# A change to a kernel

A Trainium2 kernel in Tile for eight cores. Each change is traced through the code before it is run; then its result is given, and at the end why.

## The inputs

From the reference program:

~~~python
kernel_name = 'mk_conv_preact_d1_conv_nchw512_015b0d'
_drawn_inputs = setup_float32
def setup_float32(seed: int = 0):
    np.random.seed(seed)
    _w = jnp.asarray
    def _rec_inputs():
        import jax
        import jax.numpy as jnp
        _gk = jax.random.key(0)
        x = -0.0001732 + 1 * jax.random.normal(jax.random.fold_in(_gk, 1), (4, 512, 48, 48), jnp.float32)
        return x
    x = _rec_inputs()
    def _L0_conv_setup():
        import jax, jax.numpy as jnp
        import numpy as np
        HEADS = 8
        key = jax.random.key(0)
        ks = jax.random.split(key, 6)
        b, c, w, h = (4, 512, 48, 48)
        qc, vc = (512, 512)
        s = 1.0 / np.sqrt(c)
        return {'x': jax.random.normal(ks[0], (b, c, w, h), dtype=jnp.float32), 'Wq': jax.random.normal(ks[1], (qc, c), dtype=jnp.float32) * s, 'Wk': jax.random.normal(ks[2], (qc, c), dtype=jnp.float32) * s, 'Wv': jax.random.normal(ks[3], (vc, c), dtype=jnp.float32) * s, 'Wsc': jax.random.normal(ks[4], (vc, c), dtype=jnp.float32) * s, 'gamma': jax.random.normal(ks[5], (1, vc, 1, 1), dtype=jnp.float32)}
    _L0_conv_all = _L0_conv_setup()
    _L0_conv_in = {k: v for k, v in _L0_conv_all.items() if k in ('Wq', 'Wk', 'Wv', 'Wsc', 'gamma', )}
    del _L0_conv_all
    return {
        "x": x,
        "L0_conv_Wq": _L0_conv_in["Wq"],
        "L0_conv_Wk": _L0_conv_in["Wk"],
        "L0_conv_Wv": _L0_conv_in["Wv"],
        "L0_conv_Wsc": _L0_conv_in["Wsc"],
        "L0_conv_gamma": _L0_conv_in["gamma"],
    }
def setup_float32(seed=0):
    import zlib
    import numpy as np
    out = dict(_drawn_inputs(seed))
    spreads = {}
    factors = {}
    for name, (base, spread) in spreads.items():
        noise = np.random.default_rng([zlib.crc32(name.encode()), seed]).standard_normal(out[name].shape)
        drawn = base * np.exp(spread * noise) if base else spread * noise
        out[name] = jnp.asarray(drawn.astype(out[name].dtype))
    for name, factor in factors.items():
        out[name] = (out[name] * factor).astype(out[name].dtype)
    return out
def setup_inputs():
    return {k: jnp.asarray(v).astype(jnp.bfloat16) for k, v in setup_float32(0).items()}
~~~

## The kernel

This version passes the check below.

~~~python
from concourse import mybir
import concourse.bass as bass
from concourse.masks import make_identity
BF = mybir.dt.bfloat16
F32 = mybir.dt.float32
AF = mybir.ActivationFunctionType
ALU = mybir.AluOpType
ET = mybir.EngineType
N = 2304
C = 512
NB = N // 128
KC = 512
CHUNKS = [[(i * 256, 256, (0, 1)) for i in range(9)],
          [(i * 256, 256, (0, 1)) for i in range(8)] + [(2048, 256, (1,)), (2048, 256, (0,))]]
LAST = (1, 9)
BACKLOG = 18
GSTEPS = 5.0
PTB = 36
REC_LO, REC_HI = 1e-30, 1e25
EPS = 1e-5
def input_shard_spec():
    return {
        "x": (("core_a", "core_b"), None, None, None),
        "L0_conv_Wq": ("hbm", None),
        "L0_conv_Wk": ("hbm", None),
        "L0_conv_Wv": ("hbm", None),
        "L0_conv_Wsc": ("hbm", None),
        "L0_conv_gamma": (None, "hbm", None, None),
    }
def kernel(tc, ins, outs):
    nc = tc.nc
    x = ins["x"][:, :, :, :].rearrange("b c h w -> (b c) (h w)")
    wd = [ins["L0_conv_" + w] for w in ("Wq", "Wk", "Wv", "Wsc")]
    gam = ins["L0_conv_gamma"][:, :, :, :].rearrange("a (o p) h w -> p (a o h w)", p=128)
    outv = outs[0][:, :, :, :].rearrange("b (hh pr p) h w -> pr p (b hh) (h w)", hh=2, pr=2, p=128)
    from contextlib import ExitStack
    with ExitStack() as es:
        const = es.enter_context(tc.sbuf_pool(name="const", bufs=1))
        big = es.enter_context(tc.sbuf_pool(name="big", bufs=1))
        small = es.enter_context(tc.sbuf_pool(name="small", bufs=1))
        ptp = es.enter_context(tc.sbuf_pool(name="ptp", bufs=PTB))
        work = es.enter_context(tc.sbuf_pool(name="work", bufs=2))
        rcvp = es.enter_context(tc.sbuf_pool(name="rcvp", bufs=1))
        sps = es.enter_context(tc.psum_pool(name="sps", bufs=2))
        mps = es.enter_context(tc.psum_pool(name="mps", bufs=1))
        xs = [big.tile([128, N], BF, name=f"x{c}") for c in range(4)]
        wr = [[big.tile([128, C], BF, name=f"wr{i}{p}") for p in range(2)] for i in range(2)]
        wr2 = [big.tile([128, 2, C], BF, name=f"wr{i}") for i in (2, 3)]
        wr += [[t[:, p] for p in range(2)] for t in wr2]
        gm = small.tile([128, 2], BF, name="gm")
        def load_x(c, lo=0, hi=N):
            nc.sync.dma_start(out=xs[c][:, lo:hi], in_=x[c * 128:(c + 1) * 128, lo:hi])
        def load_w(i, p):
            nc.sync.dma_start(out=wr[i][p][:], in_=wd[i][p * 128:(p + 1) * 128, :])
        PIECES = [(0, 512, 1152), (1152, 1664, N)]
        for c in range(4):
            for lo, mid, hi in PIECES:
                load_x(c, lo, hi)
        load_w(0, 0)
        load_w(1, 0)
        nc.sync.dma_start(out=wr2[0][:], in_=wd[2].rearrange("(p r) c -> r p c", p=2))
        with nc.allow_non_contiguous_dma(reason="256 gammas"):
            nc.sync.dma_start(out=gm[:], in_=gam)
        load_w(0, 1)
        load_w(1, 1)
        nc.sync.dma_start(out=wr2[1][:], in_=wd[3].rearrange("(p r) c -> r p c", p=2))
        pid = nc.sync.partition_id()
        xown = big.tile([128, 2, N], BF, name="xown")
        nc.sync.dma_start(out=xown[:], in_=x[bass.ds((pid % 2) * 256, 256), :].rearrange("(o p) n -> p o n", p=128))
        one = const.tile([128, 1], F32, name="one")
        nc.vector.memset(one[:], 1.0)
        epst = const.tile([128, 1], F32, name="epst")
        nc.vector.memset(epst[:], EPS)
        dummy = small.tile([128, 2], F32, name="dummy")
        nc.scalar.activation(dummy[:, 0:1], one[:], AF.Sqrt)
        ident = const.tile([128, 128], BF, name="ident")
        make_identity(nc, ident[:])
        ND = 1024
        G = const.tile([128, 128], F32, name="G")
        Gd = const.tile([128, 128], F32, name="Gd")
        for g_, val in ((G, 1.0 / (16 * N)), (Gd, ND / (16.0 * N))):
            nc.gpsimd.memset(g_[:], val)
            for sgn in (1, -1):
                nc.gpsimd.affine_select(
                    out=g_[:], in_=g_[:], compare_op=ALU.is_ge, fill=0.0,
                    base=0 if sgn == 1 else 15, pattern=[[-16 * sgn, 8], [0, 16]], channel_multiplier=sgn)
        va = big.tile([128, NB, 4, 65], BF, name="va")
        nc.gpsimd.memset(va[:, :, :, 64:65], 1.0)
        wqk = big.tile([128, 2, 4, 256], BF, name="wqk")
        wts = [wqk[:, 0], wqk[:, 1]] + [big.tile([128, 4, 256], BF, name=f"wts{i}") for i in (2, 3)]
        rstd = small.tile([128, 4], F32, name="rstd")
        nm = small.tile([128, 4, 2], BF, name="nm")
        qall = big.tile([128, 2, N], BF, name="qall")
        kall = big.tile([128, 2, N], BF, name="kall")
        qs = [qall[:, p] for p in range(2)]
        ks = [kall[:, p] for p in range(2)]
        qx = big.tile([128, 256], BF, name="qx")
        def transpose_weight(i, p, ps):
            for c in range(4):
                nc.tensor.transpose(ps[:, c, :], wr[i][p][:, c * 128:(c + 1) * 128], ident[:])
        def scale_weight(i, p, ps, c, eng=None):
            nc.vector.tensor_scalar(wts[i][:, c, p * 128:(p + 1) * 128], ps[:, c, :], rstd[:, c:c + 1], None, ALU.mult)
        wqk_ps = mps.tile([128, 2, 4, 128], BF, name="wqkps", tag="mX")
        foldt = mps.tile([128, 128], F32, name="foldt", tag="mY")
        gpst = sps.tile([128, 2, 512], F32, name="gps", tag="S")
        gps = gpst[:, 0, :]
        fold = [foldt[:], gpst[:, 1, 0:128]]
        q_first = mps.tile([128, 512], F32, name="qf", tag="a0")
        k_first = mps.tile([128, 512], F32, name="kf", tag="a1")
        knt = sps.tile([128, 2, 512], F32, name="kn", tag="S")
        k_next = knt[:, 0, :]
        spare = big.tile([128, 2560], BF, name="spare")
        junk = [spare[:, i * 1280:(i + 1) * 1280] for i in range(2)]
        kx = spare[:, 0:N]
        sa = [small.tile([128, 4, 2], F32, name=f"sa{i}") for i in range(2)]
        nc.gpsimd.memset(sa[0][:], 0.0)
        bn = [small.tile([128, 2, 6], F32, name=f"bn{c}") for c in range(4)]
        mv = small.tile([128, 4, 2], F32, name="mv")
        def square_sums(c, i):
            lo, mid, hi = PIECES[i]
            nc.scalar.activation(junk[0][:, 0:hi - mid], xs[c][:, mid:hi], AF.Square, accum_out=sa[i][:, c, 1:2])
        def fold_sums(c, i):
            lo, mid, hi = PIECES[i]
            for a in range(mid, hi, 128):
                nc.tensor.matmul(fold[(c + 1) % 2], ident[:], xs[c][:, a:a + 128], start=(i == 0 and a == mid), stop=(hi == N),
                                 skip_group_check=True)
        def read_fold(c):
            nc.scalar.activation(junk[1][:, 0:128], fold[(c + 1) % 2], AF.Identity, accum_out=sa[1][:, c, 0:1])
        def bstat(c, i, lo):
            nc.vector.bn_stats(bn[c][:, i, :], xs[c][:, lo:lo + 512])
        def aggr(c, step):
            m = mv[:, c, :]
            if step == 0:
                nc.vector.bn_aggr(m, bn[c][:].rearrange("p a b -> p (a b)"))
                return
            nc.vector.scalar_tensor_tensor(m[:, 1:2], m[:, 0:1], m[:, 0:1], m[:, 1:2], ALU.mult, ALU.add)
        msq = small.tile([128, 4], F32, name="msq")
        var = small.tile([128, 4], F32, name="var")
        sd = small.tile([128, 4], F32, name="sd")
        A, B = ((a, b, t[:, k, 0:2 * (b - a)].rearrange("p (c two) -> p c two", two=2))
                for a, b, t, k in ((0, 2, gpst, 0), (2, 4, knt, 1)))
        def group_sums(part):
            a, b, out = part
            for g_, t in ((G, sa[0]), (Gd, mv), (G, sa[1])):
                nc.tensor.matmul(out.rearrange("p c two -> p (c two)"), g_[:], t[:, a:b, :].rearrange("p c two -> p (c two)"),
                                 start=(t is sa[0]), stop=(t is sa[1]), skip_group_check=True)
        def means(part, *steps):
            a, b, m = part
            if 0 in steps or not steps:
                nc.vector.tensor_scalar(nm[:, a:b, 0], m[:, :, 0], -1.0, None, ALU.mult)
            if 1 in steps or not steps:
                nc.vector.scalar_tensor_tensor(nm[:, a:b, 1], m[:, :, 0], -1.0, nm[:, a:b, 0], ALU.mult, ALU.subtract)
        def scale_dve(c, a, b):
            nc.vector.tensor_scalar(wqk[:, a:b, c, 0:128], wqk_ps[:, a:b, c, :], rstd[:, c:c + 1], None, ALU.mult)
        def project(c):
            kw = dict(start=(c == 0), stop=(c == 3), skip_group_check=True)
            def bias(c):
                for i in range(2):
                    nc.tensor.matmul(gps[:, 16:17], wts[0][:, c, 0:128], nm[:, c, i:i + 1],
                                     start=(c == 0 and i == 0), stop=(c == 3 and i == 1), skip_group_check=True)
            if c == 3:
                bias(3)
            nc.tensor.matmul(q_first[:, 0:256], wts[0][:, c, 0:128], xs[c][:, 0:256], **kw)
            nc.tensor.matmul(k_first[:, 0:256], wts[1][:, c, 0:128], xs[c][:, 0:256], **kw)
            if c < 3:
                bias(c)
        bo = small.tile([128, 2], F32, name="bo")
        bq = small.tile([128, 2], F32, name="bq")
        gmf = small.tile([128, 2], F32, name="gmf")
        nc.gpsimd.tensor_copy(gmf[:], gm[:])
        for p in range(2):
            nc.gpsimd.tensor_scalar(wr[2][p][:], wr[2][p][:], gmf[:, p:p + 1], 1.0, ALU.mult, ALU.mult)
        def warm(w, n):
            for i in range(n):
                nc.tensor.matmul(k_first[:, 0:w], ident[:], xs[0][:, 0:w], start=True, stop=True, skip_group_check=True)
        with tc.manual_schedule(engines={ET.PE, ET.Activation, ET.DVE}):
            for c in range(4):
                for i, (lo, mid, hi) in enumerate(PIECES):
                    bstat(c, i, lo)
                    square_sums(c, i)
                    fold_sums(c, i)
                    if c < 2 or (c, i) == (2, 0):
                        warm(128, 3)
                    if (c, i) == (2, 1):
                        group_sums(A)
                    if c and i == 0:
                        aggr(c - 1, 0)
                        aggr(c - 1, 1)
                        if c == 3:
                            nc.scalar.activation(msq[:, 0:2], A[2][:, :, 0], AF.Square)
                        read_fold(c - 1)
            nc.vector.tensor_tensor(var[:, 0:2], A[2][:, :, 1], msq[:, 0:2], ALU.max)
            aggr(3, 0)
            nc.vector.tensor_tensor(var[:, 0:2], var[:, 0:2], msq[:, 0:2], ALU.subtract)
            aggr(3, 1)
            read_fold(3)
            nc.scalar.activation(sd[:, 0:2], var[:, 0:2], AF.Sqrt, bias=epst[:])
            means(A)
            nc.vector.reciprocal(rstd[:, 0:2], sd[:, 0:2])
            transpose_weight(0, 0, wqk_ps[:, 0])
            warm(128, 2)
            transpose_weight(1, 0, wqk_ps[:, 1])
            group_sums(B)
            warm(128, 3)
            scale_dve(0, 0, 2)
            nc.scalar.activation(msq[:, 2:4], B[2][:, :, 0], AF.Square)
            nc.vector.tensor_tensor(var[:, 2:4], B[2][:, :, 1], msq[:, 2:4], ALU.max)
            scale_dve(1, 0, 2)
            nc.vector.tensor_tensor(var[:, 2:4], var[:, 2:4], msq[:, 2:4], ALU.subtract)
            means(B)
            nc.scalar.activation(sd[:, 2:4], var[:, 2:4], AF.Sqrt, bias=epst[:])
            nc.scalar.activation(dummy[:, 1:2], one[:], AF.Exp)
            nc.vector.reciprocal(rstd[:, 2:4], sd[:, 2:4])
            scale_dve(2, 0, 1)
            scale_dve(2, 1, 2)
            scale_dve(3, 0, 2)
            project(0)
            project(1)
            for i in range(5):
                nc.tensor.matmul(foldt[:], ident[:], xs[0][:, 0:128], start=True, stop=True, skip_group_check=True)
            project(2)
            project(3)
            for c in range(4):
                nc.tensor.matmul(k_next[:, 0:256], wts[1][:, c, 0:128], xs[c][:, 256:512], start=(c == 0), stop=(c == 3),
                                 skip_group_check=True)
            nc.scalar.copy(ks[0][:, 0:256], k_first[:, 0:256])
            nc.vector.tensor_scalar(qs[0][:, 0:256], q_first[:, 0:256], gps[:, 16:17], None, ALU.add)
            nc.scalar.copy(ks[0][:, 256:512], k_next[:, 0:256])
            nc.vector.tensor_copy(bq[:, 0:1], gps[:, 16:17])
        class Group:
            def __init__(self, units, finish):
                self.units, self.finish = units, finish
        def acc_group(tags, shape, pieces, finish):
            state = {}
            def open_():
                state["t"] = [mps.tile(shape, F32, name="g" + tg, tag=tg) for tg in tags]
            units = []
            for i, (osl, lh, rh, st_) in enumerate(pieces):
                def unit(i=i, osl=osl, lh=lh, rh=rh, st_=st_):
                    if i == 0:
                        open_()
                    for half in range(2):
                        nc.tensor.matmul(osl(state["t"][half], half), lh(half), rh(half),
                                         start=st_, stop=True, skip_group_check=True)
                units.append(unit)
            return Group(units, lambda: finish(state["t"]))
        hs = lambda h: slice(h * 64, h * 64 + 64)
        def qk_group(which, p, lo, w, tags):
            dst = (qs, ks)[which][p]
            wt = wts[which]
            pieces = [(lambda t, h: t[:, 0:w],
                       lambda h, c=c: wt[hs(h), c, p * 128:(p + 1) * 128],
                       lambda h, c=c: xs[c][hs(h), lo:lo + w], c == 0) for c in range(4)]
            def finish(t):
                tmp = work.tile([128, 512], F32, name="ptmp")
                if which == 0:
                    nc.vector.tensor_scalar(tmp[:, 0:w], t[0][:, 0:w], bq[:, p:p + 1], None, ALU.add)
                else:
                    nc.vector.tensor_copy(tmp[:, 0:w], t[0][:, 0:w])
                nc.vector.tensor_tensor(dst[:, lo:lo + w], t[1][:, 0:w], tmp[:, 0:w], ALU.add)
            return acc_group(tags, [128, 512], pieces, finish)
        def k_whole_group(lo, tag):
            st_ = {}
            def unit(c):
                if c == 0:
                    st_["t"] = mps.tile([128, 512], F32, name="kw", tag=tag)
                nc.tensor.matmul(st_["t"][:, 0:256], wts[1][:, c, 0:128], xs[c][:, lo:lo + 256], start=(c == 0), stop=(c == 3),
                                 skip_group_check=True)
            return Group([lambda c=c: unit(c) for c in range(4)],
                         lambda: nc.vector.tensor_copy(ks[0][:, lo:lo + 256], st_["t"][:, 0:256]))
        def v_group(p, g, tags):
            n = min(4, NB - 4 * g)
            pieces = []
            for b in range(n):
                m = (4 * g + b) * 128
                for c in range(4):
                    pieces.append((lambda t, h, b=b: t[:, b, :],
                                   lambda h, c=c, m=m: xs[c][hs(h), m:m + 128],
                                   lambda h, c=c: wts[2][hs(h), c, p * 128:(p + 1) * 128], c == 0 and b == 0))
            def finish(t):
                tmp = work.tile([128, 512], F32, name="ptmp")
                nc.vector.tensor_copy(tmp[:, 0:n * 128], t[0][:, 0:n].rearrange("p a b -> p (a b)"))
                nc.vector.tensor_tensor(va[:, 4 * g:4 * g + n, 2 * p:2 * p + 2, 0:64],
                                        t[1][:, 0:n].rearrange("p b (h d) -> p b h d", h=2),
                                        tmp[:, 0:n * 128].rearrange("p (b h d) -> p b h d", b=n, h=2), ALU.add)
            return acc_group(tags, [128, 4, 128], pieces, finish)
        def weight_group(kind, tags):
            st = {}
            src = [wr[0][1], wr[1][1]] if kind == "qk" else [wr[i][p] for i in (kind,) for p in range(2)]
            def unit(a, c):
                if a == 0 and c == 0:
                    st["t"] = mps.tile([128, 2, 4, 128], BF, name="wps", tag=tags[0])
                nc.tensor.transpose(st["t"][:, a, c, :], src[a][:, c * 128:(c + 1) * 128], ident[:])
            def finish():
                ps = st["t"]
                for c in range(4):
                    if kind == "qk":
                        nc.vector.tensor_scalar(wqk[:, :, c, 128:256], ps[:, :, c, :], rstd[:, c:c + 1], None, ALU.mult)
                    else:
                        nc.vector.tensor_scalar(wts[kind][:, c, :].rearrange("p (a d) -> p a d", a=2), ps[:, :, c, :],
                                                rstd[:, c:c + 1], None, ALU.mult)
            return Group([lambda a=a, c=c: unit(a, c) for a in range(2) for c in range(4)], finish)
        def bias_group(tags):
            st = {}
            todo_ = [(0, 0, 1)] + [(1 + p, wi, p) for p in range(2) for wi in (2, 3)]
            def unit(k):
                if k == 0:
                    st["t"] = mps.tile([128, 3, 2], F32, name="bps", tag=tags[0])
                col, wi, p = todo_[k]
                for c in range(4):
                    nc.tensor.matmul(st["t"][:, col, :], wts[wi][:, c, p * 128:(p + 1) * 128], nm[:, c, :],
                                     start=(k == 0 and c == 0), stop=True, skip_group_check=True)
            def finish():
                t = small.tile([128, 3, 2], F32, name="bsb")
                nc.vector.tensor_copy(t[:], st["t"][:])
                nc.vector.tensor_tensor(bq[:, 1:2], t[:, 0, 0:1], t[:, 0, 1:2], ALU.add)
                nc.vector.tensor_tensor(bo[:], t[:, 1:3, 0], t[:, 1:3, 1], ALU.add)
            return Group([lambda k=k: unit(k) for k in range(5)], finish)
        on = {}
        rall = rcvp.tile([128, 8, N], BF, name="rall")
        recv = [rall[:, :, ch * 256:(ch + 1) * 256] for ch in range(9)]
        onz = small.tile([128, 2, 128], BF, name="onz")
        nc.gpsimd.memset(onz[:, :, 0:64], 0.0)
        rflag = rcvp.tile([128, 8, 5], BF, name="rflag")
        recs = small.tile([128, 72], F32, name="recs")
        okay8 = small.tile([1, 1], mybir.dt.int32, name="okay8")
        clamp = small.tile([128, 72], F32, name="clamp")
        off = small.tile([128, 72], F32, name="off")
        headm = small.tile([128, 2], F32, name="headm")
        nc.gpsimd.memset(headm[:], 0.0)
        for h in range(2):
            nc.gpsimd.memset(headm[hs(h), h:h + 1], 1.0)
        flag = small.tile([128, 5], BF, name="flag")
        isin = small.tile([128, 8, 5], BF, name="isin")
        ones = const.tile([128, 1], BF, name="ones")
        nc.gpsimd.memset(ones[:], 1.0)
        def rec_slice(p, lo, w):
            a = (p * NB + lo // 128) * 2
            return recs[:, a:a + w // 64].rearrange("p (j h) -> p h j", h=2)
        def out_of_range(a, b, out):
            nc.vector.tensor_scalar(clamp[:, a:b], recs[:, a:b], REC_LO, REC_HI, ALU.max, ALU.min)
            nc.vector.tensor_tensor(out, clamp[:, a:b], recs[:, a:b], ALU.subtract)
        SENDS = [[(0, 1), (2, 3), (4, 5), (6, 7), (8,)], [(0, 1), (2, 3), (4, 5), (6,), (7,), (8,), (9,)]]
        def send(p, ch, y, cc):
            lo, w, heads = CHUNKS[p][ch]
            rows = hs(heads[0]) if len(heads) == 1 else slice(0, 128)
            k, chs = [(k, c) for k, c in enumerate(SENDS[p]) if ch in c][0]
            cc.remote_dma_broadcast_einops(rall[rows, :, lo:lo + w], y, remote_sem=cc.sems[k], repeat="R p f -> S p R f")
            if (p, ch) == LAST:
                cc.remote_dma_broadcast_einops(rflag[:], flag[:], remote_sem=cc.sems[-1], repeat="R p f -> S p R f")
            if ch == chs[-1]:
                lo = CHUNKS[p][chs[0]][0]
                w *= len(chs)
                r = rall[rows, :, lo:lo + w]
                cc.wait_inc(cc.sems[k], 16 * len(chs), acquire=[r])
                nc.sync.dma_start(out=outv[p, rows, :, lo:lo + w], in_=r)
        def sc_pieces(p, lo, w):
            return [(lambda t, h: t[:, 0:w],
                     lambda h, c=c: wts[3][hs(h), c, p * 128:(p + 1) * 128],
                     lambda h, c=c: xs[c][hs(h), lo:lo + w], c == 0) for c in range(4)]
        def fin_group(p, ch, tags, cc):
            lo, w, heads = CHUNKS[p][ch]
            if len(heads) == 1:
                return Group([lambda: one_head_fin(p, ch, tags[0], cc)], lambda: None)
            pieces = sc_pieces(p, lo, w)
            for j in range(w // 128):
                pieces.append((lambda t, h, j=j: t[:, j * 128 + h * 64:j * 128 + h * 64 + 64],
                               lambda h, j=j: on[(p, ch)][hs(h), j, :],
                               lambda h: ident[hs(h), hs(h)], False))
            def finish(t):
                tmp = work.tile([128, 512], F32, name="ptmp")
                nc.vector.scalar_tensor_tensor(tmp[:, 0:w], t[0][:, 0:w], bo[:, p:p + 1], xown[:, p, lo:lo + w],
                                               ALU.add, ALU.add)
                y = work.tile([128, 256], BF, name="y", bufs=10)
                nc.vector.tensor_tensor(y[:, 0:w], t[1][:, 0:w], tmp[:, 0:w], ALU.add)
                send(p, ch, y[:, 0:w], cc)
            return acc_group(tags, [128, 512], pieces, finish)
        ysc = small.tile([128, 256], F32, name="ysc")
        def last_sc_group(tags):
            p, ch = LAST
            lo, w, heads = CHUNKS[p][ch]
            def finish(t):
                tmp = work.tile([128, 512], F32, name="ptmp")
                nc.vector.scalar_tensor_tensor(tmp[:, 0:w], t[0][:, 0:w], bo[:, p:p + 1], xown[:, p, lo:lo + w],
                                               ALU.add, ALU.add)
                nc.vector.tensor_tensor(ysc[:], t[1][:, 0:w], tmp[:, 0:w], ALU.add)
            return acc_group(tags, [128, 512], sc_pieces(p, lo, w), finish)
        def one_head_fin(p, ch, tag, cc):
            lo, w, (h,) = CHUNKS[p][ch]
            m = 64 * (h + 1)
            ps = mps.tile([128, 512], F32, name="lastps", tag=tag)
            for j in range(2):
                nc.tensor.matmul(ps[0:m, j * 128:(j + 1) * 128], on[(p, ch)][:, j, 0:m], ident[:], start=True, stop=True,
                                 skip_group_check=True)
            y = work.tile([128, 256], BF, name="y", bufs=10)
            if (p, ch) == LAST:
                out_of_range(68, 72, flag[:, 1:5])
            nc.vector.tensor_tensor(y[hs(h), :], ps[hs(h), 0:w], ysc[hs(h), :], ALU.add)
            send(p, ch, y[hs(h), :], cc)
        def last_fin(cc):
            one_head_fin(*LAST, PAIRS[st["acc"]][1], cc)
            cc.wait_inc(cc.sems[-1], 16, acquire=[rflag[:]])
        steps = []
        for p in range(2):
            for ch, (lo, w, heads) in enumerate(CHUNKS[p]):
                per = 1024 // (w * len(heads))
                for m in range(0, NB, per):
                    steps.append((p, ch, list(range(m, min(NB, m + per)))))
        T = len(steps)
        HALF = sum(1 for s_ in steps if s_[0] == 0)
        first_step = {}
        for t, (p, ch, ml) in enumerate(steps):
            first_step.setdefault((p, ch), t)
        def cols(t):
            p, ch, ml = steps[t]
            return len(ml) * CHUNKS[p][ch][1] * len(CHUNKS[p][ch][2])
        def t_exp(t):
            return 0.06 + cols(t) * 0.825e-3
        def t_S(t):
            return 0.02 + cols(t) * 0.25e-3
        def t_PV(t):
            return cols(t) / 128 * 0.035
        PAIRS = {"m": ("mX", "mY"), "a": ("a0", "a1")}
        pt_t, acc_t = {}, {}
        def emit_S(t):
            p, ch, ml = steps[t]
            lo, w, heads = CHUNKS[p][ch]
            S = sps.tile([128, 2, 512], F32, name="S", tag="S")
            if len(heads) == 2:
                for i, m in enumerate(ml):
                    for h in range(2):
                        nc.tensor.matmul(S[:, h, i * w:(i + 1) * w], ks[p][hs(h), m * 128:(m + 1) * 128],
                                         qs[p][hs(h), lo:lo + w], start=True, stop=True, skip_group_check=True)
            else:
                for i, m in enumerate(ml):
                    g = i % 2
                    k_, q_ = (ks[p], qs[p][:, lo:lo + w]) if g == heads[0] else (kx, qx)
                    nc.tensor.matmul(S[:, g, (i // 2) * w:(i // 2 + 1) * w], k_[hs(g), m * 128:(m + 1) * 128],
                                     q_[hs(g), :], start=True, stop=True, skip_group_check=True)
            pt = ptp.tile([128, 2, 512], BF, name="pt")
            n = cols(t) // 2
            nc.scalar.activation(pt[:, :, 0:n], S[:, :, 0:n], AF.Exp)
            pt_t[t] = pt
        def emit_PV(t, bank):
            p, ch, ml = steps[t]
            lo, w, heads = CHUNKS[p][ch]
            J = w // 128
            if ml[0] == 0:
                banks = (0,) if (p, ch) == LAST else (0, 1)
                acc_t["a"] = [mps.tile([128, 512], F32, name=f"ac{i}", tag=PAIRS[bank][i]) for i in banks]
            a = acc_t["a"]
            pt = pt_t.pop(t)
            for i, m in enumerate(ml):
                for hi, h in enumerate(heads):
                    g, col = (h, i * w) if len(heads) == 2 else (i % 2, (i // 2) * w)
                    for j in range(J):
                        s_ = hi * J + j
                        for rows, acc in ((slice(0, 128), a[0]),) if (p, ch) == LAST else ((hs(0), a[0]), (hs(1), a[1])):
                            nc.tensor.matmul(acc[:, s_ * 65:(s_ + 1) * 65], pt[rows, g, col + j * 128:col + (j + 1) * 128],
                                             va[rows, m, 2 * p + h, :], start=(m == 0 and s_ == 0),
                                             stop=(m == NB - 1), skip_group_check=True)
            if ml[-1] < NB - 1:
                return
            n = len(heads) * J * 65
            if (p, ch) == LAST:
                o1 = a[0]
            else:
                o0 = work.tile([128, 260], F32, name="o0")
                nc.vector.tensor_copy(o0[:, 0:n], a[0][:, 0:n])
                o1 = work.tile([128, 260], F32, name="o1")
                nc.vector.tensor_tensor(o1[:, 0:n], a[1][:, 0:n], o0[:, 0:n], ALU.add)
            o1v = o1[:, 0:n].rearrange("p (h j d) -> p h j d", h=len(heads), j=J)
            rec = rec_slice(p, lo, w)
            rec = rec if len(heads) == 2 else rec[:, heads[0]:heads[0] + 1, :]
            nc.vector.reciprocal(rec, o1v[:, :, :, 64])
            if heads == (1,):
                o = onz
            else:
                o = work.tile([128, 2, 128], BF, name="on", bufs=10)
            for hi, h in enumerate(heads):
                nc.vector.tensor_tensor(o[:, 0:J, h * 64:(h + 1) * 64], o1v[:, hi, :, 0:64],
                                        rec[:, hi, :].unsqueeze(2).to_broadcast([128, J, 64]), ALU.mult)
            on[(p, ch)] = o
            if (p, ch + 1) == LAST:
                out_of_range(0, 68, off[:, 0:68])
                with nc.allow_low_precision(reason="zero or not"):
                    nc.vector.tensor_reduce(flag[:, 0:1], off[:, 0:68], mybir.AxisListType.X, ALU.add,
                                            apply_absolute_value=True)
        todo = []
        def kgroups(p, j0):
            return [("k", p, j * KC, min(KC, N - j * KC), first_step[(p, 0)] + 2 * j - 3 * p) for j in range(j0, 5)]
        def qgroups(p, lo0):
            out = []
            for lo in range(lo0, N, KC):
                d = min(first_step[(p, ch)] for ch, (l, w, hd) in enumerate(CHUNKS[p]) if l >= lo) - 4 - 4 * (p == 1 and lo == 2048)
                out.append(("q", p, lo, min(KC, N - lo), d))
            return out
        def vgroups(p):
            return [("v", p, g, first_step[(p, 0)] + 10 + 2 * g) for g in range(5)]
        todo = [("K", lo, lo // 256) for lo in (512, 768, 1280, 1792)] + [("k", 0, lo, 256, lo // 256) for lo in (1024, 1536, 2048)] + [("w", 2, 9.5)] + kgroups(1, 0) + [("q", 0, 256, 256, 9)] + qgroups(0, 512) + qgroups(1, 0) + vgroups(0) + vgroups(1)
        todo += [("w", 3, 24), ("w", "qk", 32), ("b", 33), ("s", T - 12)]
        todo.sort(key=lambda it: it[-1])
        exp_end = [0.0] * T
        st = dict(pe=0.0, dve=0.0, pv=0, whole=False, acc=None)
        free_at = {"m": 0.0, "a": 0.0}
        ready_q = {(0, c0): 0.3 for c0 in range(0, 256, 128)}
        ready_k = {(0, m): 0.0 for m in range(4)}
        ready = {}
        cur = {"g": None}
        ccx = {}
        sent = {0: 0, 1: 0}
        def dve(*cols):
            t0 = max(st["dve"], st["pe"] + 0.2)
            for n in cols:
                t0 += 0.2 + n * 1.05e-3
            st["dve"] = t0 - 0.1
            return t0
        def free_pair():
            ok = [b for b in ("m", "a") if b != st["acc"] and free_at[b] <= st["pe"]]
            return ok[0] if ok else None
        def start_group(it):
            bank = free_pair()
            tags = PAIRS[bank]
            k = it[0]
            if k == "f":
                w = CHUNKS[it[1]][it[2]][1]
                g, u, ev = fin_group(it[1], it[2], tags, ccx[it[1]]), w * 0.54e-3, (w, w)
            elif k in "qk":
                g, u, ev = qk_group("qk".index(k), it[1], it[2], it[3], tags), it[3] * 0.54e-3, (it[3], it[3])
            elif k == "K":
                g, u, ev = k_whole_group(it[1], tags[0]), 0.16, (160,)
            elif k == "v":
                g, u, ev = v_group(it[1], it[2], tags), 0.067, (512, 512)
            elif k == "s":
                g, u, ev = last_sc_group(tags), 0.067, (128, 128)
            elif k == "w":
                g, u, ev = weight_group(it[1], tags), 0.1, (800,)
            else:
                g, u, ev = bias_group(tags), 0.16, (10, 10)
            cur["g"] = dict(it=it, units=list(g.units), u=u, fin=g.finish, bank=bank, ev=ev)
        def turn(whole):
            if st["whole"] != whole:
                st["pe"] += 0.11
                st["whole"] = whole
        def run_unit():
            g = cur["g"]
            g["units"].pop(0)()
            turn(g["it"][0] in "Kwb")
            st["pe"] += g["u"]
            if g["units"]:
                return
            g["fin"]()
            done = dve(*g["ev"])
            free_at[g["bank"]] = done
            it = g["it"]
            if it[0] == "K":
                for m in range(it[1] // 128, it[1] // 128 + 2):
                    ready_k[(0, m)] = done
            elif it[0] == "k":
                for m in range(it[2] // 128, (it[2] + it[3]) // 128):
                    ready_k[(it[1], m)] = done
            elif it[0] == "q":
                if it[1] == 1 and it[2] == 2048:
                    for h in range(2):
                        nc.sync.dma_start(out=qx[hs(1 - h), :], in_=qs[1][hs(h), 2048:N])
                        nc.sync.dma_start(out=kx[hs(1 - h), :], in_=ks[1][hs(h), :])
                    ready["x"] = done + 4
                for c0 in range(it[2], it[2] + it[3], 128):
                    ready_q[(it[1], c0)] = done
            elif it[0] == "f":
                sent[it[1]] += 1
            elif it[0] in "bs":
                ready[it[0]] = done
            elif it[0] == "w":
                ready[("w", it[1])] = done
            elif it[0] == "v":
                ready[it[:3]] = done
            cur["g"] = None
        def can_start(it):
            now = st["pe"]
            if it[0] == "f":
                return ready.get("s" if (it[1], it[2] + 1) == LAST else "b", 1e9) <= now and ready[("on", it[1], it[2])] - 0.6 <= now
            if it[0] == "v":
                return ready.get(("w", 2), 1e9) <= now
            if it[0] == "b":
                return max(ready.get(("w", w), 1e9) for w in (2, 3, "qk")) <= now
            if it[0] in "qk" and it[1] == 1:
                return max(ready.get(("w", "qk"), 1e9), ready.get("b", 1e9)) <= now
            if it[0] == "s":
                return max(ready.get(("w", 3), 1e9), ready.get("b", 1e9)) <= now
            return True
        def slack(t):
            return min([it[-1] - t - GSTEPS * (i + 1) for i, it in enumerate(todo)] + [1000])
        def try_fill(t):
            now = st["pe"]
            phase1 = t < 24 or any(it[:2] == ("v", 0) for it in todo) or (cur["g"] and cur["g"]["it"][:2] == ("v", 0))
            if cur["g"] is not None:
                run_unit()
                return True
            u = st["pv"]
            pv_ok = False
            if u < t and not phase1:
                p, ch, ml = steps[u]
                pv_ok = (exp_end[u] + 0.1 <= now and all(ready.get(("v", p, m // 4), 1e9) <= now for m in ml)
                         and (ml[0] > 0 or free_pair()))
            nxt = None
            if free_pair():
                for i, it in enumerate(todo):
                    if can_start(it):
                        nxt = i
                        break
            first = t - u < min(BACKLOG if t > 60 else 20, 2 + (T - t) // 8) or (slack(t) < 0 and t - u < PTB - 3)
            if pv_ok and (nxt is None or not first or T - t < 10):
                if ml[0] == 0:
                    st["acc"] = free_pair()
                emit_PV(u, st["acc"])
                turn(False)
                st["pe"] += t_PV(u)
                st["pv"] += 1
                p, ch, ml = steps[u]
                if ml[-1] == NB - 1:
                    w = CHUNKS[p][ch][1]
                    if (p, ch) != LAST:
                        n = w * len(CHUNKS[p][ch][2]) // 2
                        free_at[st["acc"]] = dve(n, n) + 0.1
                        st["acc"] = None
                        ready[("on", p, ch)] = dve(5, w // 2, w // 2)
                        todo.append(("f", p, ch, t + 8 - 5 * (T - t < 30)))
                        todo.sort(key=lambda it: it[-1])
                return True
            if nxt is not None:
                start_group(todo.pop(nxt))
                run_unit()
                return True
            return False
        def s_ready(t):
            p, ch, ml = steps[t]
            lo, w, heads = CHUNKS[p][ch]
            r = max(ready_q.get((p, c0), 1e9) for c0 in range(lo, lo + w, 128))
            r = max([r] + [ready_k.get((p, m), 1e9) for m in ml])
            if len(heads) == 1:
                r = max(r, ready.get("x", 1e9))
            if t >= 2:
                r = max(r, exp_end[t - 2] + 0.05)
            if t - st["pv"] >= PTB - 1:
                r = 1e9
            return r
        def body(t0, t1):
            for t in range(t0, t1):
                guard = 0
                while s_ready(t) > st["pe"]:
                    if not try_fill(t):
                        st["pe"] += 0.05
                    guard += 1
                    assert guard < 5000, (t, steps[t], todo[:3], st, free_at)
                while t < 9 and t and exp_end[t - 1] - st["pe"] > 0.6 and try_fill(t):
                    pass
                emit_S(t)
                turn(False)
                st["pe"] += t_S(t)
                exp_end[t] = max(st["pe"] + 0.2, exp_end[t - 1] if t else 0) + t_exp(t)
        with tc.manual_schedule(engines={ET.PE, ET.Activation, ET.DVE}):
            with tc.collective(replica_groups=[list(range(8))], sems=len(SENDS[0]),
                               shared_outs=[rall[:]]) as cc0:
                ccx[0] = cc0
                t = 0
                while sent[0] < len(CHUNKS[0]):
                    body(t, t + 1)
                    t += 1
            with tc.collective(replica_groups=[list(range(8))], sems=len(SENDS[1]) + 1,
                               shared_outs=[rall[:], rflag[:]]) as cc1:
                ccx[1] = cc1
                body(t, T)
                guard = 0
                while st["pv"] < T or cur["g"] is not None or todo:
                    if not try_fill(T):
                        st["pe"] += 0.05
                    guard += 1
                    assert guard < 5000
                last_fin(cc1)
            flags = mps.tile([1, 40], F32, name="flags", tag=PAIRS["a" if st["acc"] == "m" else "m"][1])
            nc.vector.tensor_scalar(isin[:], rflag[:], 0.0, None, ALU.is_equal)
            nc.tensor.matmul(flags[:], ones[:], isin[:].rearrange("p a b -> p (a b)"), start=True, stop=True)
            with nc.allow_low_precision(reason="a count of at most 5120"):
                nc.vector.tensor_reduce(okay8[:], flags[:], mybir.AxisListType.X, ALU.add)
        qf, kf, xf = (t[:].rearrange("p a n -> p (a n)") for t in (qall, kall, xown))
        vf = va[:].rearrange("p m h d -> p m (h d)")
        def redo(p, qst, kst, h, o):
            parts = [(0, 1024), (1024, 2048), (2048, N)]
            S = [sps.tile([128, 2, 512], F32, name="S", tag="S"), sps.tile([128, 2, 512], F32, name="S", tag="S"),
                 mps.tile([128, 1, 512], F32, name="S3", tag="mX")]
            mx = work.tile([128, 4], F32, name="mx")
            for t, (lo, hi) in zip(S, parts):
                for a in range(lo, hi, 512):
                    b = min(hi, a + 512)
                    nc.tensor.matmul(t[:, (a - lo) // 512, 0:b - a], qst[:], kst[lo // 1024][:, (a - lo) // 512, 0:b - a],
                                     start=True, stop=True, skip_group_check=True)
            views = [t[:].rearrange("p a b -> p (a b)")[:, 0:hi - lo] for t, (lo, hi) in zip(S, parts)]
            for k, v_ in enumerate(views):
                nc.vector.tensor_reduce(mx[:, k:k + 1], v_, mybir.AxisListType.X, ALU.max)
            nc.vector.tensor_reduce(mx[:, 3:4], mx[:, 0:3], mybir.AxisListType.X, ALU.max)
            neg = work.tile([128, 1], F32, name="neg")
            nc.vector.tensor_scalar(neg[:], mx[:, 3:4], -1.0, None, ALU.mult)
            acc = mps.tile([128, 512], F32, name="acr", tag="a0")
            m = 0
            for v_, (lo, hi) in zip(views, parts):
                pr = ptp.tile([128, 2, 512], BF, name="pt")
                prf = pr[:].rearrange("p a b -> p (a b)")
                nc.scalar.activation(prf[:, 0:hi - lo], v_, AF.Exp, bias=neg[:])
                tr = mps.tile([128, 8, 128], BF, name="tr", tag="mY")
                n = (hi - lo) // 128
                for b in range(n):
                    nc.tensor.transpose(tr[:, b, :], prf[:, b * 128:(b + 1) * 128], ident[:])
                pt = ptp.tile([128, 2, 512], BF, name="pt")
                ptv = pt[:].rearrange("p a b -> p (a b)")
                nc.vector.tensor_copy(ptv[:, 0:hi - lo], tr[:, 0:n, :].rearrange("p a b -> p (a b)"))
                for b in range(n):
                    nc.tensor.matmul(acc[:, 0:65], ptv[:, b * 128:(b + 1) * 128], vf[:, m, bass.ds(p * 130 + h * 65, 65)],
                                     start=(m == 0), stop=(m == NB - 1), skip_group_check=True)
                    m += 1
            r_ = work.tile([128, 1], F32, name="rr")
            nc.vector.reciprocal(r_[:], acc[:, 64:65])
            nc.vector.tensor_scalar(o, acc[:, 0:64], r_[:], None, ALU.mult)
        count = nc.values_load(okay8[0:1, 0:1], min_val=0, max_val=5120)
        with tc.If(count != 5120, preferred_fallthrough_block=False):
            with tc.For_i(0, 2, 1) as p:
                with tc.For_i(0, NB, 1) as i:
                    o = work.tile([128, 128], BF, name="on", bufs=10)
                    kst = []
                    for a in range(0, N, 1024):
                        t = ptp.tile([128, 2, 512], BF, name="pt")
                        n = min(1024, N - a)
                        nc.vector.tensor_copy(t[:].rearrange("p a b -> p (a b)")[:, 0:n], kf[:, bass.ds(p * N + a, n)])
                        kst.append(t)
                    with tc.For_i(0, 2, 1) as h:
                        qst = work.tile([128, 128], BF, name="qst", bufs=1)
                        nc.vector.tensor_scalar(qst[:], qf[:, bass.ds(p * N + i * 128, 128)], headm[:, bass.ds(h, 1)],
                                                None, ALU.mult)
                        redo(p, qst, kst, h, o[:, bass.ds(h * 64, 64)])
                    ps = mps.tile([128, 128], F32, name="ps", tag="a1")
                    for c in range(4):
                        nc.tensor.matmul(ps[:], wts[3][:, c, bass.ds(p * 128, 128)], xs[c][:, bass.ds(i * 128, 128)],
                                         start=(c == 0), stop=False, skip_group_check=True)
                    nc.tensor.matmul(ps[:], o[:], ident[:], start=False, stop=True, skip_group_check=True)
                    xo = xf[:, bass.ds(p * N + i * 128, 128)]
                    nc.vector.scalar_tensor_tensor(xo, ps[:], bo[:, bass.ds(p, 1)], xo, ALU.add, ALU.add)
            for p in range(2):
                with tc.collective(replica_groups=[list(range(8))], sems=1, shared_outs=[rall[:]]) as cc:
                    cc.remote_dma_broadcast_einops(rall[:], xown[:, p], remote_sem=cc.sems[0], repeat="R p f -> S p R f")
                    cc.wait_inc(cc.sems[0], 16, acquire=[rall[:]])
                    nc.sync.dma_start(out=outv[p], in_=rall[:])
~~~

## The check

Each version is built for the chip and then run in the instruction-level simulator with its race detector on. The run must end, and the outputs must be finite and agree with the reference within bounds. A version can fail by a data race, a semaphore race, a deadlock, NaN or inf, wrong values, a read of memory that it has not written, or a refusal by the build. The simulator fills memory that was never written with NaN and refuses most reads of bytes that still belong to an earlier tile. Tile gives a tile its slot at its first write; tiles of one tag take their slots in the order in which the code first writes them, while other ready work may be reordered; a deadlock over slots is found when the kernel is built. The race detector takes semaphore waits and drains, with what follows from them, as order. Queue order serves between TensorE's matmuls and transposes, except in the row-tile case below; on another engine it does not order a compute instruction's write after an earlier compute instruction's read, whatever the distance. It also counts as data races, when nothing orders them, two engines on one PSUM bank and 32-partition quadrant, reads included; two matmuls from different row tiles of one tiling mode into one bank and quadrant; and two Pool instructions in which different Q7 cores both read or both write the same 16 partitions, the cores being counted from each operand's start partition. A wait on an engine's compute instruction covers its earlier compute instructions. Most reads of SBUF or PSUM bytes last written under another tensor's name are refused, padding included.

## Change 1, to the kernel above

~~~diff
--- before.py
+++ after.py
@@ -137,6 +137,7 @@
         msq = small.tile([128, 4], F32, name="msq")
         var = small.tile([128, 4], F32, name="var")
         sd = small.tile([128, 4], F32, name="sd")
+        wlate = small.tile([128, 2, 2, 128], BF, name="wlate")
         A, B = ((a, b, t[:, k, 0:2 * (b - a)].rearrange("p (c two) -> p c two", two=2))
                 for a, b, t, k in ((0, 2, gpst, 0), (2, 4, knt, 1)))
         def group_sums(part):
@@ -189,17 +190,18 @@
                         if c == 3:
                             nc.scalar.activation(msq[:, 0:2], A[2][:, :, 0], AF.Square)
                         read_fold(c - 1)
+            transpose_weight(0, 0, wqk_ps[:, 0])
+            warm(128, 2)
+            transpose_weight(1, 0, wqk_ps[:, 1])
             nc.vector.tensor_tensor(var[:, 0:2], A[2][:, :, 1], msq[:, 0:2], ALU.max)
             aggr(3, 0)
             nc.vector.tensor_tensor(var[:, 0:2], var[:, 0:2], msq[:, 0:2], ALU.subtract)
             aggr(3, 1)
             read_fold(3)
             nc.scalar.activation(sd[:, 0:2], var[:, 0:2], AF.Sqrt, bias=epst[:])
+            nc.scalar.copy(wlate[:], wqk_ps[:, :, 2:4, :])
             means(A)
             nc.vector.reciprocal(rstd[:, 0:2], sd[:, 0:2])
-            transpose_weight(0, 0, wqk_ps[:, 0])
-            warm(128, 2)
-            transpose_weight(1, 0, wqk_ps[:, 1])
             group_sums(B)
             warm(128, 3)
             scale_dve(0, 0, 2)
@@ -211,9 +213,8 @@
             nc.scalar.activation(sd[:, 2:4], var[:, 2:4], AF.Sqrt, bias=epst[:])
             nc.scalar.activation(dummy[:, 1:2], one[:], AF.Exp)
             nc.vector.reciprocal(rstd[:, 2:4], sd[:, 2:4])
-            scale_dve(2, 0, 1)
-            scale_dve(2, 1, 2)
-            scale_dve(3, 0, 2)
+            for c in (2, 3):
+                nc.vector.tensor_scalar(wqk[:, :, c, 0:128], wlate[:, :, c - 2, :], rstd[:, c:c + 1], None, ALU.mult)
             project(0)
             project(1)
             for i in range(5):
@@ -476,7 +477,7 @@
             if heads == (1,):
                 o = onz
             else:
-                o = work.tile([128, 2, 128], BF, name="on", bufs=10)
+                o = work.tile([128, 2, 128], BF, name="on", bufs=8)
             for hi, h in enumerate(heads):
                 nc.vector.tensor_tensor(o[:, 0:J, h * 64:(h + 1) * 64], o1v[:, hi, :, 0:64],
                                         rec[:, hi, :].unsqueeze(2).to_broadcast([128, J, 64]), ALU.mult)
@@ -503,7 +504,7 @@
         exp_end = [0.0] * T
         st = dict(pe=0.0, dve=0.0, pv=0, whole=False, acc=None)
         free_at = {"m": 0.0, "a": 0.0}
-        ready_q = {(0, c0): 0.3 for c0 in range(0, 256, 128)}
+        ready_q = {(0, c0): 0.2 for c0 in range(0, 256, 128)}
         ready_k = {(0, m): 0.0 for m in range(4)}
         ready = {}
         cur = {"g": None}
@@ -725,7 +726,7 @@
         with tc.If(count != 5120, preferred_fallthrough_block=False):
             with tc.For_i(0, 2, 1) as p:
                 with tc.For_i(0, NB, 1) as i:
-                    o = work.tile([128, 128], BF, name="on", bufs=10)
+                    o = work.tile([128, 128], BF, name="on", bufs=8)
                     kst = []
                     for a in range(0, N, 1024):
                         t = ptp.tile([128, 2, 512], BF, name="pt")
~~~

### Trace

1. The hunks in order.
   - `wlate = small.tile([128, 2, 2, 128], BF, name="wlate")`: a new SBUF tile, 1024 bytes per partition, pool `small` with bufs=1, own tag.
   - The eight transposes of `transpose_weight(0, 0, ...)` and `transpose_weight(1, 0, ...)`, with `warm(128, 2)` between, move up to just after the statistics loop. They write `wqk_ps`, tag "mX".
   - `nc.scalar.copy(wlate[:], wqk_ps[:, :, 2:4, :])` is added after the first `Sqrt`: ScalarE, PSUM to SBUF.
   - `scale_dve(2, ...)` and `scale_dve(3, ...)` become two VectorE `tensor_scalar` from `wlate`.
   - `on` goes from bufs=10 to bufs=8, in `emit_PV` and in the fallback loop.
   - `ready_q` starts at 0.2 instead of 0.3, a constant of the emission model.

2. Space. `wlate` adds 2·2·128·2 = 1024 bytes. Tag "on" in `work` has tiles [128, 2, 128] BF = 512 bytes and [128, 128] BF = 256 bytes; the slot is 512 bytes, so two fewer slots free 1024 bytes. The two cancel exactly. Slot padding does not upset this: 512 and 1024 are multiples of 32. Both `on` sites name bufs=8, so the tag stays consistent. Space is unchanged.

3. Moved transposes: who writes their inputs? `wr[0][0]` and `wr[1][0]` come from `load_w(0, 0)` and `load_w(1, 0)`, queued after all x pieces; `ident` from `make_identity`. Tile derives waits for these reads. Can PE waiting on those weights block something the weights need? The loads are plain DMAs with no dependence on PE, so PE waits only for time.

4. Does the PE order in the manual block close a cycle? PE now runs: loop matmuls, transposes of weight 0, `warm(128, 2)`, transposes of weight 1, `group_sums(B)`. In the old order the transposes sat in the same place among PE instructions: between the loop's end and `group_sums(B)` there is no other PE instruction, since `aggr`, `read_fold`, `means` and `reciprocal` are DVE and ACT. So the PE stream is unchanged. `read_fold(3)` reads `fold[(3 + 1) % 2]` = `fold[0]` = `foldt`, tag "mY", written by `fold_sums(3, ·)` before. The transposes write "mX", another bank. `warm` writes `k_first`, tag "a1".

5. First-write order of slots. `wqk_ps` is the first tile of "mX" in either version; the next "mX" tile comes in the second block via `start_group`. No tag's order changes. `wlate` is alone on its tag.

6. The new copy. Source `wqk_ps[:, :, 2:4, :]` is [128, 2, 2, 128] BF in PSUM; `wlate[:]` is [128, 2, 2, 128] BF in SBUF. Shapes agree. The PSUM tile has 2·4·128·2 = 2048 bytes, one bank. ScalarE may read PSUM in any dtype at a multiple of its element size, and the output is SBUF, so the narrow PSUM-write rule does not arise. It reads c=2,3 for both weights, all written by the eight transposes.

7. Question: does ACT reading "mX" collide with another engine? PE finishes its eight transposes, then `group_sums(B)` goes to `knt`, the `warm(128, 3)` to `k_first`. DVE reads the same bank in `scale_dve(0, 0, 2)` and `scale_dve(1, 0, 2)`. These follow the ACT copy in program order. ScalarE read against VectorE read on one bank × quadrant is a collision by the Trainium skill's PSUM page. Tile orders same-bank pairs of two engines within a tensor, reads included, so `scale_dve(0)` waits on the copy. Both name `wqk_ps`, so the bank tracker sees them. The collision closes here.

8. Does that wait form a deadlock? ACT order: `read_fold(3)`, `Sqrt` on `var[:, 0:2]`, copy to `wlate`, `Square` of B, `Sqrt` on B, `Exp`. DVE order: `var` max, `aggr(3, 0)`, subtract, `aggr(3, 1)`, `means(A)`, `reciprocal(rstd[:, 0:2])`, `scale_dve(0)`, `var[:, 2:4]` max, `scale_dve(1)`, subtract, `means(B)`, `reciprocal(rstd[:, 2:4])`.
   - ACT `Sqrt` waits on the DVE subtract, which precedes `reciprocal`.
   - The copy waits on PE transposes, which wait on DMA.
   - DVE `scale_dve(0)` waits on the copy; `max` on B waits on ACT `Square` after the copy.
   - `group_sums(B)` on PE waits on `sa[1]` from `read_fold(3)` and on `mv` from `aggr(3, 1)`, both before.
   Every edge points forward in the written order, so there is no cycle.

9. `group_sums(B)` and the other banks. B lies in `knt[:, 1, ...]`, unchanged. A lies in `gpst[:, 0, 0:4]`, and the transposes do not touch it. A transpose of 2-byte elements clears the `has_written` bits of its own bank: "mX" only, where nothing accumulates. Unchanged.

10. The new scalings. For c=2: `wqk[:, :, 2, 0:128]` is [128, 2, 128], input `wlate[:, :, 0, :]` is [128, 2, 128], scalar `rstd[:, 2:3]` F32 after `reciprocal(rstd[:, 2:4])`. For c=3: `wlate[:, :, 1, :]`. Index a runs over Wq and Wk in both, as `wqk_ps[:, a, c, :]` did. `copy` is BF to BF, so values equal the PSUM values. The op with one scalar and None matches `scale_dve`. `wlate` is written by ACT before DVE reads it; Tile emits that wait. The old code's split c=2 pieces are one instruction now, same bytes. DVE's same-engine read of `rstd` after `reciprocal` also gets its wait from Tile.

11. Later use of "mX". After the copy and `scale_dve(1)`, `wqk_ps` has no reader. Its release depends on all accessors, the ACT copy included; a later group's first matmul on "mX" waits for them.

12. ACT tables: `Sqrt`, copy, `Square`, `Sqrt`, `Exp`. Copy sits in every set, so values are unaffected.

13. `on` with 8 slots. Does an `on` tile stay alive past 8 allocations? It is written at the end of a chunk's PV and read by `fin_group`'s unit, which becomes ready after "b" and `wts[3]`. Two-head chunks number 9 for p=0 and 8 for p=1, plus chunk (1, 8) with heads (1,) on `onz` and (1, 9) on `on`: 18 allocations. The ninth needs an earlier chunk's fin to have run on PE. "b" has deadline 33 and PV starts only from t ≥ 24 with all v(0) done. Each chunk takes 9 steps (per = 1024/512 = 2, 18/2). A fin is queued with deadline t+8 and is preferred over PV when `first` is false.

14. Could eight chunks finish PV with no fin emitted? `pv_ok` with `first` true chooses PV over `nxt` only when `not first`... Correction: the condition is `nxt is None or not first or T - t < 10`, so a shallow backlog runs todo work first and a deep backlog runs PV. Under a deep backlog fins could wait. The lag is capped at `PTB - 1` = 35 steps, about 4 chunks, so catching up yields near 4 chunks of PV in a row. Also `nxt` is taken as soon as no PV is ready or the accumulator needs a bank. Step 0's loop ends p=0 only when `sent[0]` reaches 9, and PV of p=1 may run ahead within the same lag. Eight unfinished chunks, 72 steps, exceeds that lag unless fins starve.

15. At the tail, T − t < 10 prefers PV whenever `pv_ok`. The PV backlog there is at most 35 steps, with fewer than 10 more steps to come, plus any queued fins. Chunk-end fins with `T - t < 30` come due sooner, and during p=1 the backlog threshold falls as `2 + (T - t) // 8`. Nine simultaneous `on` tiles would need several already queued, which is possible only with a saturated backlog. The full timing model cannot be run by hand; this is the residual risk.

16. `ready_q` 0.2: the start `st["pe"]` is 0.0, and emission of step 0 may begin up to 0.1 earlier in the model, two 0.05 `try_fill` trips fewer. It shifts the emission order slightly. Real waits are derived by Tile, so only the schedule moves; `qs[0][:, 0:256]` is written in the first block before any S. A reordering could affect slots of "pt" or "on", but `s_ready` still guards `PTB`.

17. Weighing. The riskiest new access is ACT reading bank "mX" next to DVE's `scale_dve(0)`; Tile's same-bank serialization within `wqk_ps` closes it, and step 8 shows no cycle. The small remaining doubt is eight `on` slots, which would appear as a build-time deadlock. The forecast is a pass.

Verdict before the run: it passes the check (chance of passing: 83 in 100).

### Result

The version passed the check.

## Why change 1 passed

A near version was refused by the build:

~~~text
ValueError: Not enough space for pool "rcvp" with 36.09375 kb per partition, max_allocated=0 in MemoryType.SB. There was 36.0625 kb per partition left
Pool allocated at kernel.py:54
~~~

From that version to this one:

~~~diff
--- before.py
+++ after.py
@@ -478,5 +478,5 @@
                 o = onz
             else:
-                o = work.tile([128, 2, 128], BF, name="on", bufs=10)
+                o = work.tile([128, 2, 128], BF, name="on", bufs=8)
             for hi, h in enumerate(heads):
                 nc.vector.tensor_tensor(o[:, 0:J, h * 64:(h + 1) * 64], o1v[:, hi, :, 0:64],
@@ -727,5 +727,5 @@
             with tc.For_i(0, 2, 1) as p:
                 with tc.For_i(0, NB, 1) as i:
-                    o = work.tile([128, 128], BF, name="on", bufs=10)
+                    o = work.tile([128, 128], BF, name="on", bufs=8)
                     kst = []
                     for a in range(0, N, 1024):
~~~

The easiest place to break is SBUF space. The near version differs only in `bufs=10` for `on`, and the build refused it: pool `rcvp` needs 36.09375 kb and 36.0625 kb were left. That is 36960 bytes against 36928, so it was 32 bytes short. The need is recounted as `rall`, 8·2304·2 = 36864 bytes, plus `rflag`, 80 bytes padded to 96.

`wlate` costs 2·2·128·2 = 1024 bytes. Two fewer `on` slots of 2·128·2 = 512 bytes return 1024, which leaves 992 spare. The `bufs=8` lines therefore keep the version buildable. The deciding rule, that a pool must fit the bytes left, is the message's.

The price is slot reuse: `emit_PV` makes 18 allocations of `on` over eight slots, with one more site in the fallback loop, and the passing build shows no slot deadlock.

The new ScalarE read of `wqk_ps` shares its bank with `scale_dve(0, 0, 2)`. That pair would be a collision by the Trainium skill's PSUM page. Both name the same tile, so Tile serializes them, and every wait points to earlier code.

On a chip. No chip run of this version is shown, and a pass in the simulator leaves that open.

The trace in hindsight. The forecast was right. Step 2 decided space, with an exact 1024-byte balance, though without showing how tight the limit was; steps 7 and 8 closed the bank and the cycle.

Step 13 is false in "preferred over PV when `first` is false": the condition has `not first`, so a ready PV wins then, and the fin can win over it only when `first` is true and `T - t < 10` does not hold; step 14 has the sense right. Its "Each chunk takes 9 steps" holds for the two-head chunks only: a one-head chunk has `per` = 4 and takes 5.

Step 14 is false in "or the accumulator needs a bank": `nxt` is sought only under `if free_pair():`, so when no pair is free for a new accumulator, no todo group can start either.

Step 16 is false in "up to 0.1 earlier" and in "two 0.05 `try_fill` trips fewer". The first call runs a `K` unit, taking `st["pe"]` to 0.11 + 0.16 = 0.27, which exceeds 0.2 but not 0.3. One `K` unit fewer precedes step 0, which starts at 0.27 instead of 0.43.

Steps 14 and 15 left the eight slots as a guess; the passing build settles that.

To carry over. When a change adds an SBUF tile to a nearly full kernel and pays for it with fewer buffers, add both sides up in bytes per partition, then check that the reduced tag's live tiles still fit its slots.
